# A change to a kernel

A Trainium2 kernel in raw Bass. Each change is traced through the code before it is run; then its result is given, and at the end why.

## The inputs

From the reference program:

~~~python
kernel_name = 'mk_gnn_ffn_d2_gnn_r8_9b8a14'
~~~

The reference program's inputs, by name, type and shape:

~~~text
x: float32 [1250, 512]
src: int32 [40000]
dst: int32 [40000]
L0_gnn_Ws_self: float32 [3, 512, 512]
L0_gnn_Ws_neigh: float32 [3, 512, 512]
L0_gnn_bs: float32 [3, 512]
L0_ffn_gate_w: float32 [16, 512]
L0_ffn_expert_bias: float32 [16]
L0_ffn_shared_gate_up: float32 [1024, 512]
L0_ffn_shared_down: float32 [512, 512]
L0_ffn_expert_gate_up: float32 [16, 1024, 512]
L0_ffn_expert_down: float32 [16, 512, 512]
L1_gnn_norm1_g: float32 [512]
L1_gnn_norm1_b: float32 [512]
L1_gnn_norm2_g: float32 [512]
L1_gnn_norm2_b: float32 [512]
L1_gnn_W_conv: float32 [512, 512]
L1_gnn_b_conv: float32 [512]
L1_gnn_Wq: float32 [512, 512]
L1_gnn_Wk: float32 [512, 512]
L1_gnn_Wv: float32 [512, 512]
L1_gnn_Wo: float32 [512, 512]
L1_gnn_proj: float32 [256, 64]
L1_ffn_input_patterns: float32 [256, 512]
L1_ffn_process_input_weights: float32 [1024, 256]
L1_ffn_process_values: float32 [1024, 256]
L1_ffn_output_input_weights: float32 [256, 256]
L1_ffn_output_patterns: float32 [256, 512]
~~~

## The kernel

This version passes the check below. Parts that the changes do not touch are left out, as marked.

~~~python
from contextlib import ExitStack
import concourse.bass as bass
import concourse.mybir as mybir
F32 = mybir.dt.float32
F32R = mybir.dt.float32r
BF16 = mybir.dt.bfloat16
FP16 = mybir.dt.float16
I32 = mybir.dt.int32
U32 = mybir.dt.uint32
ALU = mybir.AluOpType
ACT = mybir.ActivationFunctionType
AX = mybir.AxisListType
N_TOK, D = 1250, 512
TP = 125
NT = N_TOK // TP
KD = D // 128
# ... lines 17 to 20 left out
RUNS = ECH // RUN
WIN = 40
KEYS = NT * WIN
PASSES = -(-N_TOK // WIN)
# ... lines 25 to 27 left out
STATIC_RUNS = RUNS - 1
STEPS = 104
N_GNN = 3
NORM_EPS = 1e-5
N_EXP, TOP_K, D_FF = 16, 3, 512
HF = D_FF // 2
SLOTS = 128
UNIT = 32
PER_BLOCK = SLOTS // UNIT
MAX_UNITS = (N_TOK * TOP_K + N_EXP * (2 * UNIT - 1)) // UNIT
# ... lines 38 to 44 stand in the diff
DENSE_TILES = -(-N_DENSE // TP)
K_EPS = 1e-6
N_PROC, D_PV, K_PROC = 1024, 256, 128
# ... lines 48 to 55 left out
    def up(self):
        self.n += 1
        return 1
def build(nc, a):
    with ExitStack() as ctx:
        def sb(name, shape, dt=F32):
            return ctx.enter_context(nc.sbuf_tensor("sb_" + name, shape, dt))[:]
        def sem(name):
            return ctx.enter_context(nc.semaphore(name))
        def sb_twice(name, shape):
            with nc.sbuf_tensor("sb_" + name, shape, F32) as plain:
                first = plain[:]
            return first, sb(name + "_r", shape, F32R)
        x_res = sb("x_res", [TP, NT, D])
# ... lines 70 to 73 left out
        htok, htok_r = sb_twice("htok", [TP, NT, D])
# ... lines 75 to 78 left out
        z_reg, z_reg_r = sb_twice("z_reg", [128, NT * D])
        w_reg, w_reg_r = sb_twice("w_reg", [128, 2, 6 * 1024])
        w_conv_flat = w_conv.rearrange("p k n -> p (k n)")
        blk = sb("blk", [128, 3584])
# ... lines 83 to 98 left out
        more_i = sb("more_i", [TP, 1], I32)
        base_i = sb("base_i", [1, RUNS + 1], I32)
        turn_i = sb("turn_i", [1, PASSES], I32)
        win_at = sb("win_at", [TP, 3])
# ... lines 103 to 112 stand in the diff
        n_unit_i = sb("n_unit_i", [128, N_EXP], I32)
        n_unit_f = sb("n_unit_f", [128, N_EXP])
        whole_i = sb("whole_i", [128, N_EXP], I32)
        base_f = sb("base_f", [128, N_EXP])
        one16 = sb("one16", [128, N_EXP])
# ... lines 118 to 126 stand in the diff
        dst_i = z_reg[0:TP, ECH:2 * ECH].bitcast(I32)
        tile_i = z_reg[0:TP, 2 * ECH:3 * ECH].bitcast(I32)
# ... lines 129 to 140 left out
        first_dst, base = (w_conv_flat[0:TP, 1600 + n * RUNS:1600 + (n + 1) * RUNS] for n in range(2))
# ... lines 142 to 154 left out
        node_row = blk[0:TP, 2560:3584].rearrange("p (r d) -> p r d", d=D)
        normed = w_reg[0:TP, 1, 0:4 * D].rearrange("p (r n) -> p r n", r=4)
        HALF_T = NT // 2
        z_hi_rows = [z_reg_r[0:TP, i * D:(i + 1) * D] for i in range(NT)]
# ... lines 159 to 166 stand in the diff
            return v.rearrange("p (t n) -> p t n", t=NT)
        aff, score, hot, prod = (by_tile(small(n)) for n in (0, 1, 2, 3))
        ones_hot = [by_tile(small(4 + k)) for k in range(TOP_K)]
        exp_iota, rank = by_tile(small(7)), by_tile(small(8))
        top8 = small(9)[:, 0:8 * NT].rearrange("p (t n) -> p t n", t=NT)
        top8_i = small(10)[:, 0:8 * NT].bitcast(U32).rearrange("p (t n) -> p t n", t=NT)
        top8_f = small(11)[:, 0:8 * NT].rearrange("p (t n) -> p t n", t=NT)
        sel_aff = small(12)[:, 0:TOP_K * NT].rearrange("p (t n) -> p t n", t=NT)
# ... lines 175 to 180 stand in the diff
        work = htok_flat[0:1, 1536:]
        vals = work[:, 0:4 * N_EXP].rearrange("p (v n) -> p v n", v=4)
        NUMBER, WHOLE, REST, FIRST = range(4)
# ... lines 184 to 187 left out
        turn_vals = work[:, 736:736 + 8 * N_TURNS * N_EXP].rearrange("p (t v n) -> p t v n", v=4, n=N_EXP)
        turn_iota = work[:, 3040:3040 + N_TURNS]
        pairs_i = work[:, 3076:3077].bitcast(I32)
        in_pairs, blocks_in, blocks_to, to_need = (work[:, 3080 + n * N_TURNS:3080 + (n + 1) * N_TURNS] for n in range(4))
# ... lines 192 to 198 stand in the diff
        shared_steps = [(o, w, f) for o, w in TOK_CHUNKS for f in range(KD)]
        xg = blk[:, 0:512]
        xgT = blk[:, 512:1024].rearrange("p (k n) -> p k n", k=KD)
        hid = blk[:, 1024:1536]
# ... lines 203 to 210 stand in the diff
            return w_reg[:, slot, :] if slot < LAST_SLOT else hT_conv[:, 0:6 * 1024]
        def expert_views(slot):
# ... lines 213 to 219 stand in the diff
        attn = blk[:, 1536:2560].rearrange("p (t d) -> p t d", d=D)
        projT = blk[:, 2560:2816]
        kv = blk[:, 2816:3076].rearrange("p (r m d) -> p r m d", r=2, m=2)
        mean_w = blk[0:TP, 3076:3201]
# ... lines 224 to 249 left out
        scale = DH ** -0.25
# ... lines 251 to 260 left out
        rest = htok_flat[:, 0:2048].rearrange("p (r n) -> p r n", r=2)
# ... lines 262 to 278 left out
        ld_edges, ld_x, ld_w0, ld_w1, ld_router = (sem("ld_" + n) for n in ("edges", "x", "w0", "w1", "router"))
        ld_shared_up, ld_shared_down = (sem("ld_shared_" + n) for n in ("up", "down"))
        ld_up = [sem(f"ld_slot{n}_up") for n in range(3)]
        ld_down = [sem(f"ld_slot{n}_down") for n in range(3)]
# ... lines 283 to 290 stand in the diff
            sem(n) for n in ("edge_pool", "edge_vec", "dst_turned", "runs_spread"))
        IDENT, IOTAS, WIN_IOTA, TURNS, A_ZERO = 2, 4, 5, 7, 8
        CONSTS, DST_F, NEG_LO, KEY0, REACH, KEY = 5, 6, 7, 8, 11, 13
        lo_squared, lo_ready, hot_ready, adj_mm, adj_added = (
            sem(n) for n in ("lo_squared", "lo_ready", "hot_ready", "adj_mm", "adj_added"))
        adj_whole, above_seen, flag_mm, flag_ready = (
            sem(n) for n in ("adj_whole", "above_seen", "flag_mm", "flag_ready"))
        deg_mm, deg_in, deg_turned, self_in, bias_added = (
            sem(n) for n in ("deg_mm", "deg_in", "deg_turned", "self_in", "bias_added"))
        ln_moments, ln_std, ln_out = (sem(n) for n in ("ln_moments", "ln_std", "ln_out"))
        turned, hT_in = sem("turned"), sem("hT_in")
        z_mm, z_hi, z_lo = (sem(n) for n in ("z_mm", "z_hi", "z_lo"))
        counts_in, half_mm = (sem(n) for n in ("counts_in", "half_mm"))
# ... lines 304 to 310 stand in the diff
        gate_mm, up_mm, sil_ready, hid_s_ready, down_mm, x_shared = (
            sem(n) for n in ("gate_mm", "up_mm", "sil_ready", "hid_s_ready", "down_mm", "x_shared"))
        s_pass, s_idx, s_col, s_row, s_out = (
# ... lines 314 to 321 stand in the diff
        XN_COEF = KD + 1
        DIAG_MM, KM_MM, KMAX_TURNED, K_BIAS_MM = 1, 9, 10, 11
        MEAN_W, HALF, V_ONES, DIAG, KM_READ, K_MAX8, K_DIAG, K_BIAS = 1, 4, 5, 6, 14, 15, 17, 19
        head_pe, head_vec, head_act = (sem("head_" + n) for n in ("pe", "vec", "act"))
# ... lines 326 to 328 left out
        at_turned, attnT_in, ha_mm, ha_in, shifted = (
            sem(n) for n in ("at_turned", "attnT_in", "ha_mm", "ha_in", "shifted"))
        conv_added, y_ready, mean_mm, centered, squared, var_mm, var_std, scaled_vec, scaled_pool, x_two = (
            sem(n) for n in ("conv_added", "y_ready", "mean_mm", "centered", "squared", "var_mm",
                             "var_std", "scaled_vec", "scaled_pool", "x_two"))
        ia_mm, ia_in, chosen_pool, proc_mm, acts_in = (
            sem(n) for n in ("ia_mm", "ia_in", "chosen_pool", "proc_mm", "acts_in"))
        thr_guess, thr_refined, thr_final, counted_a, counted_b, counted_c = (
            sem(n) for n in ("thr_guess", "thr_refined", "thr_final", "counted_a", "counted_b", "counted_c"))
        neg_ready, bad_ready, bad_mm, bad_in, exp_ready = (
            sem(n) for n in ("neg_ready", "bad_ready", "bad_mm", "bad_in", "exp_ready"))
# ... lines 340 to 348 left out
        def tile(i):
            return slice(i * TP, (i + 1) * TP)
        def vec_moments(e, n, i):
            e.bn_stats(stats[:, i, :], x_res[:, i, :]).then_inc(v_own, v.up())
            e.wait_ge(v_own, v.n)
            e.bn_aggr(mv[:, i, :], stats[:, i, :]).then_inc(ln_moments, 1)
# ... lines 355 to 357 left out
        def vec_rstd(e, n, i):
            e.wait_ge(ln_std, n * NT + i + 1)
            e.reciprocal(rstd[:, i:i + 1], rstd[:, i:i + 1]).then_inc(v_own, v.up())
            rstd_step[i] = v.n
        def vec_normed(e, n, i, out):
            e.wait_ge(v_own, rstd_step[i])
            e.tensor_scalar(out, x_res[:, i, :], mv[:, i, 0:1], rstd[:, i:i + 1],
                            ALU.subtract, ALU.mult).then_inc(ln_out, 1)
# ... lines 366 to 375 left out
        def every(t, first, gap):
            i, rest = divmod(t - first, gap)
# ... lines 378 to 382 left out
        def counts_at(l, n):
            at = (count_ring if l < N_GNN else conv_ring)
            return at[n % len(at)].rearrange("p (s n) -> p s n", s=HALF_T)
        FIRST_LN, FIRST_Z = 4, 10
        def of_tiles(t, s, first=0, last=NT):
            return [first + t - s] if 0 <= t - s < last - first else []
        v, g_ = Count(), Count()
# ... lines 390 to 394 left out
        def turn_of(e, turn):
            return e.bass.s_assert_within(
                turn, 0, PASSES - 1,
                skip_runtime_bounds_check_because="there are PASSES turns at most")
        def run_of(e, run):
            return e.bass.s_assert_within(
                run, 0, RUNS - 1,
                skip_runtime_bounds_check_because="the loop ends before RUNS")
        def unit_of(e, u):
# ... lines 404 to 409 stand in the diff
            return from_table(e, T_VALUE * NUMBER + kind, turn, 0, N_EXP - 1)
        def whole_of(e, turn):
            return from_table(e, T_VALUE * WHOLE + T_A, turn, 1, (N_TOK + UNIT) // SLOTS)
        def rest_of(e, kind, turn):
            return from_table(e, T_VALUE * REST + kind, turn, 1, PER_BLOCK)
        def first_of(e, kind, turn):
# ... lines 416 to 421 stand in the diff
            return (e.value_load(tab_i[0:1, T_TURNS:T_TURNS + 1], min_val=2, max_val=N_EXP),
                    e.value_load(tab_i[0:1, T_END:T_END + 1], min_val=3, max_val=N_TURNS - 1))
# ... lines 424 to 429 left out
        def sync(e):
            e.dma_start(src_i, a["src"]).then_inc(ld_edges, 16)
            e.dma_start(dst_i, a["dst"]).then_inc(ld_edges, 16)
            e.dma_start(x_res[0:112], x_dram[0:112]).then_inc(ld_x, 16)
            e.dma_start(x_res[112:TP], x_dram[112:TP]).then_inc(ld_x, 16)
            e.dma_start(blk[0:TP, 0:N_GNN * D], a["L0_gnn_bs"].partition_broadcast(TP)).then_inc(ld_w0, 16)
            e.dma_start(w_flat[:, 0:2 * KD * D], a["w_gnn"][:, 0:2 * KD * D]).then_inc(ld_w0, 16)
            e.dma_start(w_flat[:, 2 * KD * D:], a["w_gnn"][:, 2 * KD * D:]).then_inc(ld_w1, 16)
# ... lines 438 to 442 left out
            for i in range(NT):
                e.wait_ge(ln_out, NT + i + 1)
                e.dma_start(rows_dram[tile(i), :], normed[:, i % 4, :]).then_inc(rows_stored[i % 4], 16)
            for n in range(4):
# ... lines 447 to 458 stand in the diff
                    for kind, slot in ((T_A, a_slots[j]), (T_B, LAST_SLOT)):
                        x = number_of(e, kind, pair * 2 + j)
                        free = 2 * j + (2 if kind == T_B else 1)
                        e.wait_ge(slot_free, pair * 4 + free)
                        sync_weights(e, x, slot)
            turns, end = turns_of(e)
            with e.Fori(turns, end) as turn:
                x = number_of(e, T_B, turn)
                free = from_table(e, T_NEED, turn, 4, 3 * N_TURNS)
# ... lines 468 to 480 stand in the diff
                e.dma_start(rows3[:, n, :], a[name].partition_broadcast(TP)).then_inc(ld_norms, 16)
            e.wait_ge(y_ready, NT)
            e.dma_start(w_reg[:, 0, KD * D:], a["w_last"][:, KD * D:]).then_inc(ld_last, 16)
            e.wait_ge(z_mm, 4 * NT)
            e.dma_start(w_conv_flat, a["w_values"]).then_inc(ld_values, 16)
            e.wait_ge(neigh_mm, 4 * NT)
            e.dma_start(w_oi_flat, a["w_oi"]).then_inc(ld_values, 16)
            for i in range(NT):
# ... lines 489 to 513 stand in the diff
            e.affine_select(out=ident, in_=ident, compare_op=ALU.not_equal, fill=1.0, base=0, pattern=[[-1, 128]],
                            channel_multiplier=1).then_inc(edge_pool, 1)
            e.iota(neg_iota, [[-1, TP]], base=0, channel_multiplier=0,
# ... lines 517 to 521 left out
            e.memset(turn_i, 0).then_inc(edge_pool, 1)
            e.wait_ge(edge_pool, TURNS - 1)
# ... lines 524 to 532 stand in the diff
            e.wait_ge(route_pool, BEFORE - 1)
            e.affine_select(out=before, in_=before, compare_op=ALU.is_gt, fill=0.0, base=0, pattern=[[1, TP]],
# ... lines 535 to 577 stand in the diff
                e.tensor_tensor(x_res[:, i, :], x_res[:, i, :], rows3[:, 2, :], ALU.add).then_inc(shifted, 1)
            e.wait_ge(scaled_vec, 1)
            e.wait_ge(squared, NT)
            for i in range(1, NT, 2):
                e.tensor_tensor(htok[:, i, :], htok[:, i, :], sc2, ALU.mult).then_inc(scaled_pool, 1)
# ... lines 583 to 585 left out
            for i in range(NT):
# ... lines 587 to 592 left out
                e.tensor_tensor(rest[:, i % 2, :], below[:, i % 2, :], acts[:, i, :], ALU.mult).then_inc(chosen_pool, 1)
        def act_z_hi(e, l, i, b):
            e.wait_ge(z_mm, l * NT + i + 1)
            e.copy(z_hi_rows[i], psum[0:TP, b, :]).then_inc(z_hi, 1)
        def act_counts(e, l, i):
            for h in range(2):
# ... lines 599 to 604 left out
                e.copy(counts_at(l, n), adj[:, h * HALF_T:(h + 1) * HALF_T, tile(i)]).then_inc(counts_in, 1)
        def act_self(e, i):
            e.wait_ge(self_mm, i + 1)
            e.copy(self_view(i), psum[0:TP, 5, 0:KD * TP].rearrange("p (k n) -> p k n", k=KD)).then_inc(self_in, 1)
            e.copy(self_tail[:, i, :], psum[0:TP, 5, KD * TP:D]).then_inc(self_in, 1)
# ... lines 610 to 615 left out
        def act_copy_rows(e, g):
            e.wait_ge(s_xt, g + 2)
            e.copy(xgT.rearrange("p k n -> p (k n)"), psum[:, 0, :]).then_inc(s_xe, 1)
        def act_block(e, g, unit):
            for h in range(2):
                e.wait_ge(s_gu, g * 2 + h + 1)
# ... lines 622 to 644 stand in the diff
        def act_exp(e, i):
            e.wait_ge(neg_ready, i + 1)
# ... lines 647 to 649 left out
        def act_bad(e, i):
            e.wait_ge(bad_mm, i + 1)
            e.copy(bad_i[:, i:i + 1], psum[0:1, 0, 0:1]).then_inc(bad_in, 1)
# ... lines 653 to 657 left out
        def act_projected(e, n):
            if n < 4:
                e.wait_ge(qkv_mm, n + 1)
                e.mul(qk[n // 2][:, 2 * (n % 2):2 * (n % 2) + 2, :].rearrange("p f n -> p (f n)"),
                      psum[:, n, :], scale).then_inc(qk_in, 1)
# ... lines 663 to 686 left out
        def scalar(e):
            e.wait_ge(edge_vec, NEG_LO)
            e.wait_ge(edge_pool, IOTAS)
            for t in range(STEPS):
                if t < STATIC_RUNS:
                    if t >= 2:
                        e.wait_ge(lo_ready, t - 1)
                    for j in range(3):
                        c = RUN * t + j
                        e.activation(sq_lo[t % 2][:, j, :], neg_iota, ACT.Square, bias=neg_lo[:, c:c + 1],
                                     scale=-1.0).then_inc(lo_squared, 1)
                if 1 <= t <= STATIC_RUNS:
# ... lines 699 to 702 left out
                    e.activation(hot_lo[r % 2][:, 0:3, :], sq_lo[r % 2], ACT.Relu, bias=1.0,
                                 scale=-1.0).then_inc(lo_ready, 1)
# ... lines 705 to 722 left out
            for n, (o, w) in enumerate(TOK_CHUNKS):
                e.wait_ge(deg_mm, 1)
                e.copy(deg_row[:, o:o + w], psum[0:1, n, 0:w]).then_inc(deg_in, 1)
            for l in range(N_GNN):
# ... lines 727 to 731 left out
                for t in range(NT + after):
# ... lines 733 to 739 left out
                        act_turned(e, i, 7, None if l == N_GNN - 1 else ACT.Relu)
                    if l == N_GNN - 1:
# ... lines 742 to 751 stand in the diff
                e.copy(logits_t[:, o:o + w], psum[0:N_EXP, c % 2, 0:w]).then_inc(route_act, 1)
            e.wait_ge(route_pe, LOGITS_TURNED)
            e.activation(aff, psum[0:TP, 1, 0:NT * N_EXP].rearrange("p (t n) -> p t n", t=NT),
                         ACT.Sigmoid).then_inc(route_act, 1)
            for n in range(len(shared_steps)):
# ... lines 757 to 778 stand in the diff
                    act_std(e, 2, i)
                if t == NT:
# ... lines 781 to 790 left out
            e.wait_ge(bn_var, XN_COEF)
            for k in range(2, KD):
# ... lines 793 to 799 stand in the diff
                for h in of_tiles(t, 1, 0, HEADS):
                    act_head_products(e, h)
# ... lines 802 to 811 left out
            for i in range(4):
                e.wait_ge(ha_mm, i + 1)
                e.copy(h_attn[:, i, :], psum[0:TP, 2 + i, :]).then_inc(ha_in, 1)
# ... lines 815 to 856 left out
            for t in range(EARLY, NT + 5):
# ... lines 858 to 877 left out
                for i in of_tiles(t, 3):
# ... lines 879 to 882 left out
                    e.activation(agg[:, i % 2, :], psum[0:TP, 3, 0:D_PV], ACT.Copy,
                                 scale=w_inv[:, i:i + 1]).then_inc(agg_in, 1)
# ... lines 885 to 924 left out
        def vec_turn_values(e):
# ... lines 926 to 940 left out
            e.wait_ge(route_pool, TURN_IOTA)
# ... lines 942 to 950 left out
        def vec_table(e):
            e.wait_ge(v_own, v.n)
            e.tensor_reduce(turns_f.rearrange("p v t -> p t v"), turn_vals, AX.X, ALU.add).then_inc(v_own, v.up())
            e.tensor_scalar(pairs_i, kind_scan[:, 0, N_EXP - 1:], 1.0, None, ALU.add).then_inc(v_own, v.up())
            e.wait_ge(v_own, v.n)
            e.tensor_scalar(turns_f[:, WHOLE:REST + 1, :], turns_f[:, WHOLE:REST + 1, :], 1.0, None,
                            ALU.max).then_inc(v_own, v.up())
            e.tensor_scalar(turns_f[:, FIRST, :], turns_f[:, FIRST, :], float(DUMMY), None, ALU.add).then_inc(v_own, v.up())
# ... lines 959 to 964 stand in the diff
            two = tab_f[:, T_TURNS:T_TURNS + 1]
            e.tensor_scalar(two, tab_f[:, T_PAIRS:T_PAIRS + 1], 2.0, None, ALU.mult).then_inc(v_own, v.up())
# ... lines 967 to 976 left out
            e.tensor_tensor(blocks_in, blocks_in, turns_f[:, REST, T_B:T_B + N_TURNS], ALU.add).then_inc(v_own, v.up())
            e.memset(in_pairs, 1.0).then_inc(v_own, v.up())
            e.wait_ge(v_own, v.n)
# ... lines 980 to 985 stand in the diff
            for h in range(2):
                e.wait_ge(s_sil, g * 2 + h + 1)
# ... lines 988 to 995 left out
            e.wait_ge(s_ht, g * 2 + 2)
            e.tensor_copy(hidT[:, 0, :], psum[:, 3, 0:128]).then_inc(s_he, 2)
# ... lines 998 to 1014 stand in the diff
            for k in range(KD):
                e.bn_stats(bst[:, k, c, :], hT[:, k, first * TP:last * TP]).then_inc(v_own, v.up())
        def vec_head_features(e, h):
# ... lines 1018 to 1024 left out
            e.scalar_tensor_tensor(q_bias[:, :, h], diag[:, 0, :, h], -1.0, q_max[:, :, h], ALU.mult,
                                   ALU.subtract).then_inc(head_vec, 1)
# ... lines 1027 to 1043 left out
        def vec_convolved(e, i):
            e.wait_ge(neigh_mm, 3 * NT + i + 1)
            total = psum[0:TP, 6 + i % 2, :]
# ... lines 1047 to 1121 left out
        def vector(e):
# ... lines 1123 to 1162 left out
            for t in range(STATIC_RUNS + 2):
# ... lines 1164 to 1173 left out
                if t >= 2:
                    r = t - 2
                    at = e.value_load(base_i[0:1, r:r + 1], min_val=0, max_val=N_TOK - WIN)
# ... lines 1177 to 1193 left out
            turns = e.value_load(more_i[0:1, 0:1], min_val=1, max_val=PASSES)
            with e.Fori(0, turns) as turn:
                first = e.value_load(turn_i[0:1, bass.ds(turn_of(e, turn), 1)], min_val=0, max_val=STATIC_RUNS)
                with e.Fori(first, RUNS) as run:
                    done = turn * RUNS + run
# ... lines 1199 to 1222 left out
                    at = e.value_load(base_i[0:1, RUNS:RUNS + 1], min_val=0, max_val=N_TOK - WIN)
# ... lines 1224 to 1247 left out
            for l in range(N_GNN):
# ... lines 1249 to 1257 left out
                else:
                    for t in range(NT + 3):
# ... lines 1260 to 1266 left out
                        for i in of_tiles(t, 1):
                            e.wait_ge(x_gnn, i + 1)
                            vec_moments(e, 1, i)
                        for i in of_tiles(t, 0):
# ... lines 1271 to 1277 stand in the diff
            e.wait_ge(route_act, AFF)
            e.wait_ge(ld_router, 32)
            e.tensor_tensor(score, aff, bias16.unsqueeze(1).to_broadcast([TP, NT, N_EXP]), ALU.add).then_inc(v_own, v.up())
# ... lines 1281 to 1289 left out
            e.wait_ge(route_pool, TOK_IOTAS)
# ... lines 1291 to 1360 left out
            for i in range(NT):
                e.wait_ge(down_mm, i + 1)
                e.tensor_tensor(x_res[:, i, :], x_res[:, i, :], psum[0:TP, 2 + i % 6, :], ALU.add).then_inc(x_shared, 1)
            e.wait_ge(down_mm, NT)
            turns, end = turns_of(e)
            with e.Fori(0, turns) as turn:
                g, rest_b = block_at(e, turn), rest_of(e, T_B, turn)
                vec_rest(e, rest_b, g)
                g = g + rest_b
                whole, rest_a = whole_of(e, turn), rest_of(e, T_A, turn)
                with e.Fori(0, whole) as i:
                    vec_block(e, g + i)
                vec_rest(e, rest_a, g + whole)
            with e.Fori(turns, end) as turn:
# ... lines 1375 to 1383 stand in the diff
                    e.memset(mean_w, 1.0 / N_TOK).then_inc(prep_vec, 1)
                    e.memset(half, 0.0).then_inc(prep_vec, 1)
# ... lines 1386 to 1638 left out
        def pe_busy(e, b, operand, n, rows=128):
            for _ in range(n):
                e.matmul(psum[0:rows, b, :], ident[0:rows, 0:rows], operand, start=True, stop=True)
        def pe_features(e, n, h, b):
            rows = slice(64 * (h % 2), 64 * (h % 2) + 64)
# ... lines 1644 to 1675 left out
        def tensor(e):
# ... lines 1677 to 1703 left out
            turns = e.value_load(more_i[0:1, 0:1], min_val=1, max_val=PASSES)
            with e.Fori(0, turns) as turn:
                first = e.value_load(turn_i[0:1, bass.ds(turn_of(e, turn), 1)], min_val=0, max_val=STATIC_RUNS)
                with e.Fori(first, RUNS) as run:
                    done = turn * RUNS + run
# ... lines 1709 to 1805 left out
            turns, end = turns_of(e)
            with e.Fori(0, pairs) as pair:
                for j in range(2):
                    turn = pair * 2 + j
                    g, rest_b = block_at(e, turn), rest_of(e, T_B, turn)
# ... lines 1811 to 1813 left out
                    whole, rest_a = whole_of(e, turn), rest_of(e, T_A, turn)
# ... lines 1815 to 1978 left out
def host_arrays(inputs):
# ... lines 1980 to 1986 left out
    out["w_shared"] = np.concatenate([by_blocks(g["L0_ffn_shared_gate_up"].T), by_blocks(g["L0_ffn_shared_down"].T)],
                                     axis=1)
# ... lines 1989 to 2017 left out
~~~

## The check

Each version is built for the chip and then run in the instruction-level simulator with its race detector on. The run must end, and the outputs must be finite and agree with the reference within bounds. A version can fail by a data race, a semaphore race, a deadlock, NaN or inf, wrong values, a read of memory that it has not written, or a refusal by the build. The simulator fills memory that was never written with NaN and refuses most reads of bytes that still belong to an earlier tile.

## Change 1, to the kernel above

~~~diff
--- before.py
+++ after.py
@@ -38,7 +38,6 @@
 DUMMY = MAX_UNITS
 UNITS = MAX_UNITS + 2 * PER_BLOCK
 N_SLOTS = UNITS * UNIT
-FILL_FROM = N_TOK * TOP_K // SLOTS * SLOTS
 N_TURNS = N_EXP + 2
 W_UP = KD * 2 * D_FF
 HEADS, DH, M_FEAT, N_DENSE = 8, 64, 256, 256
@@ -103,10 +102,9 @@
         win_key = sb("win_key", [TP, 3, RUN])
         gate_w = sb("gate_w", [128, KD, N_EXP])
         bias16 = sb("bias16", [TP, N_EXP])
-        gating = sb("gating", [TP, NT, TOP_K])
-        slot_i = sb("slot_i", [TP, TOP_K, NT], I32)
+        tok_gate = sb("tok_gate", [TP, NT, TOP_K, 2], I32)
+        gating = tok_gate.bitcast(F32)[:, :, :, 1]
         list_i = sb("list_i", [TP, NT, TOP_K], I32)
-        tok_id = sb("tok_id", [TP, NT], I32)
         picked = sb("picked", [TP, NT, N_EXP], BF16)
         before = sb("before", [TP, TP], BF16)
         ones_b = sb("ones_b", [TP, 128], BF16)
@@ -118,9 +116,9 @@
         sil, sil_r = sb_twice("sil", [128, 2, 418])
         n1 = sb("n1", [128, 2, KD])
         psum = ctx.enter_context(nc.psum_tensor("psum", [128, 8, 512], F32))
-        rows_dram = nc.dram_tensor("rows", [N_TOK, D], F32).ap()
-        list_dram = nc.dram_tensor("slot_tokens", [N_SLOTS, 1], I32).ap()
-        outs_dram = nc.dram_tensor("slot_outs", [N_SLOTS, D], F32).ap()
+        rows_dram = nc.dram_tensor("rows", [N_TOK + UNIT, D], F32).ap()
+        sums_dram = nc.dram_tensor("token_sums", [N_TOK + UNIT, D], F32).ap()
+        list_dram = nc.dram_tensor("slot_tokens", [N_SLOTS, 2], I32).ap()
         x_dram = a["x"].rearrange("(t p) d -> p t d", p=TP)
         o_dram = a["out"].rearrange("(t p) d -> t p d", p=TP)
         src_i = z_reg[0:TP, 0:ECH].bitcast(I32)
@@ -159,8 +157,9 @@
         z_lo_rows = [htok_r[:, i, :] for i in range(NT)]
         count_ring = [hT_conv_r[0:TP, KD * N_TOK + n * HALF_T * TP:KD * N_TOK + (n + 1) * HALF_T * TP] for n in range(3)]
         rt = blk[0:TP, 16:16 + 2400]
-        zero_list = blk[:, 2600:2600 + N_SLOTS // 128].bitcast(I32)
-        zero_rows = blk[:, 2660:3172]
+        empty_list = blk[:, 2600:2600 + 2 * N_SLOTS // 128].bitcast(I32)
+        empty_pairs = empty_list.rearrange("p (c o) -> p c o", o=2)
+        zero_rows = blk[0:UNIT, 2700:3212]
         def small(n, w=N_EXP * NT):
             return rt[:, n * w:(n + 1) * w]
         def by_tile(v):
@@ -175,6 +174,7 @@
         denom = small(12)[:, 40:40 + NT]
         slot_f = small(13)[:, 0:TOP_K * NT].rearrange("p (t n) -> p t n", t=NT)
         unit_i = small(14)[:, 0:TOP_K * NT].bitcast(I32).rearrange("p (t n) -> p t n", t=NT)
+        slot_i = small(14)[:, 80:80 + TOP_K * NT].bitcast(I32).rearrange("p (k t) -> p k t", k=TOP_K)
         unit_f = small(14)[:, 40:40 + TOP_K * NT].rearrange("p (t n) -> p t n", t=NT)
         logits_t = htok_flat[0:N_EXP, 0:N_TOK]
         hid_s = z_reg[:, 0:KD * N_TOK].rearrange("p (k n) -> p k n", k=KD)
@@ -192,7 +192,8 @@
         T_A, T_B = 0, N_TURNS
         T_VALUE, T_BLOCK, T_NEED, T_PAIRS, T_TURNS, T_END = (
             2 * N_TURNS, 8 * N_TURNS, 9 * N_TURNS, 10 * N_TURNS, 10 * N_TURNS + 1, 10 * N_TURNS + 2)
-        TAB = T_END + 1
+        T_LAST_REST, T_LAST_UNIT, T_LAST_ADDED = (T_END + 1 + n * N_TURNS for n in range(3))
+        TAB = T_LAST_ADDED + N_TURNS
         tab_f = work[:, 3200:3200 + TAB]
         turns_f = tab_f[:, 0:8 * N_TURNS].rearrange("p (v t) -> p v t", v=4)
         tab_i = blk[0:1, 3230:3230 + TAB].bitcast(I32)
@@ -203,8 +204,15 @@
         hidT = blk[:, 1536:2048].rearrange("p (k n) -> p k n", k=KD)
         silg = blk[:, 2048:2560].rearrange("p (h n) -> p h n", h=2)
         y_blk = blk[:, 2560:3072]
-        idx_all = blk[:, 3072:3072 + UNITS - PER_BLOCK + 1].bitcast(I32)
-        idx = blk[:, 3228:3229].bitcast(I32)
+        SPANS = UNITS - PER_BLOCK + 1
+        slot_pairs, unit_pairs = (w_conv_flat[:, at:at + 2 * n] for at, n in ((1144, SPANS), (1456, UNITS)))
+        slot_tok, unit_tok = (v.bitcast(I32).rearrange("p (u o) -> p u o", o=2)[:, :, 0] for v in (slot_pairs, unit_pairs))
+        slot_gate, unit_gate = (v.rearrange("p (u o) -> p u o", o=2)[:, :, 1] for v in (slot_pairs, unit_pairs))
+        unit_row = w_conv_flat[:, 1772:1772 + UNITS].bitcast(I32)
+        quarter = w_conv_flat[:, 1930:1931]
+        idx, to_idx = (blk[:, n:n + 1].bitcast(I32) for n in (3228, 3229))
+        y_units_a, y_units_b, y_unit = z_reg[:, 0:512], z_reg[:, 512:1024], z_reg[:, 1024:1152]
+        sum_quarters = sums_dram.rearrange("t (c n) -> (t c) n", c=PER_BLOCK)
         LAST_SLOT = 2
         a_slots = (1, 0)
         def expert_slot(slot):
@@ -213,7 +221,6 @@
             w = expert_slot(slot)
             return (w[:, 0:W_UP].rearrange("p (k n) -> p k n", k=KD),
                     w[:, W_UP:].rearrange("p (k n) -> p k n", k=KD))
-        ring = z_reg[0:TP, :].rearrange("p (r n) -> p r n", n=D)
         w_q, w_k, w_v = (w_reg[:, 1, n * 2048:(n + 1) * 2048].rearrange("p (k n) -> p k n", k=KD) for n in range(3))
         w_o = w_reg[:, 0, 0:2048].rearrange("p (k n) -> p k n", k=KD)
         rows3 = blk[0:TP, 0:1536].rearrange("p (m d) -> p m d", d=D)
@@ -283,8 +290,8 @@
         ld_wconv, ld_qkv, ld_wo, ld_proj, ld_norms, ld_last, ld_values = (
             sem("ld_" + n) for n in ("wconv", "qkv", "wo", "proj", "norms", "last", "values"))
         rows_stored = [sem(f"rows_stored{n}") for n in range(4)]
-        list_zeroed, outs_filled, list_scattered = (sem(n) for n in ("list_zeroed", "outs_filled", "list_scattered"))
-        ld_take = [sem(f"ld_take{r}") for r in range(NT)]
+        list_zeroed, sums_begun, list_scattered = (sem(n) for n in ("list_zeroed", "sums_begun", "list_scattered"))
+        ld_sums = [sem(f"ld_sums{i}") for i in range(NT)]
         out_stored = sem("out_stored")
         v_own, g_own = (sem(n) for n in ("vector_own", "pool_own"))
         edge_pool, edge_vec, dst_turned, runs_spread = (
@@ -304,7 +311,7 @@
         self_mm, neigh_mm, self_added, node_sum, x_gnn = (
             sem(n) for n in ("self_mm", "neigh_mm", "self_added", "node_sum", "x_gnn"))
         route_pool, route_pe, route_act, route_vec = (sem("route_" + n) for n in ("pool", "pe", "act", "vec"))
-        TOK_IOTAS, TURN_IOTA, BEFORE = 2, 3, 5
+        LIST_IOTA, TOK_IOTAS, TURN_IOTA, BEFORE = 1, 3, 4, 6
         LOGITS_TURNED, RANKS = 4, 5
         AFF = 4
         FILLS, ONES, PICKED, RANK_READ, SLOT, LIST, TABLE = 2, 4, 5, 6, 9, 10, 11
@@ -314,8 +321,8 @@
             sem(n) for n in ("gather_may_go", "idx_in", "idx_column", "rows_in", "block_out"))
         s_xt, s_xe, s_gu, s_sil, s_hid, s_ht, s_he, s_dn, s_y = (sem(n) for n in (
             "x_turned", "x_copied", "gate_up", "silu", "hidden", "hid_turned", "hid_copied", "down", "block_y"))
-        slot_free, stored, experts_over, take_added = (
-            sem(n) for n in ("slot_free", "blocks_stored", "experts_over", "take_added"))
+        slot_free, stored, experts_over, s_to_col = (
+            sem(n) for n in ("slot_free", "blocks_stored", "experts_over", "to_column"))
         qkv_mm, qk_in, v_in, sq_ready = (sem(n) for n in ("qkv_mm", "qk_in", "v_in", "sq_ready"))
         prep_pe, prep_vec, bn_var, bn_std, xn_ready = (
             sem(n) for n in ("prep_pe", "prep_vec", "bn_var", "bn_std", "xn_ready"))
@@ -404,6 +411,10 @@
             return e.bass.s_assert_within(
                 u, 0, DUMMY + PER_BLOCK,
                 skip_runtime_bounds_check_because="the experts' units are MAX_UNITS at most, and a dummy's behind them")
+        def unit_col(e, i):
+            return e.bass.s_assert_within(
+                i * 128, 0, (PER_BLOCK - 1) * 128,
+                skip_runtime_bounds_check_because="an expert has PER_BLOCK units at most behind its blocks")
         def from_table(e, column, turn, low, high):
             return e.value_load(tab_i[0:1, bass.ds(turn + column, 1)], min_val=low, max_val=high)
         def number_of(e, kind, turn):
@@ -416,6 +427,9 @@
             return from_table(e, T_VALUE * FIRST + kind, turn, 0, DUMMY)
         def block_at(e, turn):
             return from_table(e, T_BLOCK, turn, 0, N_SLOTS // UNIT + 2 * N_TURNS)
+        def last_of(e, turn):
+            return (from_table(e, T_LAST_REST, turn, 1, PER_BLOCK), from_table(e, T_LAST_ADDED, turn, 0, N_SLOTS // UNIT + 2 * N_TURNS),
+                    from_table(e, T_LAST_UNIT, turn, 0, DUMMY + PER_BLOCK))
         def pairs_of(e):
             return e.value_load(tab_i[0:1, T_PAIRS:T_PAIRS + 1], min_val=1, max_val=N_EXP // 2)
         def turns_of(e):
@@ -447,12 +461,11 @@
                 e.wait_ge(rows_stored[n], 16 * len(range(n, NT, 4)))
             e.wait_ge(turned, 4 * NT)
             e.wait_ge(route_vec, TABLE)
-            e.wait_ge(outs_filled, 16)
+            e.wait_ge(list_zeroed, 3 * 16)
             e.sem_inc(s_xt, 1)
             e.sem_inc(s_hid, 2)
             e.sem_inc(s_he, 2)
             e.sem_inc(s_y, 1)
-            e.sem_inc(s_out, 16)
             pairs = pairs_of(e)
             with e.Fori(0, pairs) as pair:
                 for j in range(2):
@@ -468,13 +481,14 @@
                 e.wait_ge(slot_free, free)
                 sync_weights(e, x, LAST_SLOT)
             e.dma_start(w_reg[:, 1, :], a["w_qkv"]).then_inc(ld_qkv, 16)
+            e.wait_ge(stored, 1)
+            for i in range(NT):
+                e.dma_start(x_res[:, i, :], sums_dram[tile(i), :]).then_inc(ld_sums[i], 16)
             e.wait_ge(experts_over, 1)
-            e.wait_ge(stored, 1)
             for h in range(2):
                 e.dma_start(projT[h * 64:h * 64 + 64, :], a["projT"]).then_inc(ld_proj, 16)
             e.dma_start(n1[:, 0, :], a["L1_gnn_norm1_g"]).then_inc(ld_proj, 16)
             e.dma_start(n1[:, 1, :], a["L1_gnn_norm1_b"]).then_inc(ld_proj, 16)
-            e.wait_ge(take_added, TOP_K * NT)
             e.dma_start(w_conv_flat, a["L1_gnn_W_conv"]).then_inc(ld_wconv, 16)
             e.dma_start(w_reg[:, 0, 0:KD * D], a["w_last"][:, 0:KD * D]).then_inc(ld_wo, 16)
             for n, name in enumerate(("L1_gnn_b_conv", "L1_gnn_norm2_g", "L1_gnn_norm2_b")):
@@ -489,25 +503,34 @@
                 e.wait_ge(x_last, i + 1)
                 e.dma_start(o_dram[i], x_res[:, i, :]).then_inc(out_stored, 16)
             e.wait_ge(out_stored, 16 * NT)
-        def pool_take(e, i):
-            for k in range(TOP_K):
-                n = i * TOP_K + k
-                r = n % NT
-                if n >= NT:
-                    e.wait_ge(take_added, n - NT + 1)
-                e.indirect_dma_start(
-                    ring[:, r, :], None, outs_dram,
-                    bass.IndirectOffsetOnAxis(ap=slot_i[:, k, i:i + 1], axis=0)).then_inc(ld_take[r], 16)
-        def pool_gather(e, g, unit, rows):
-            e.tensor_copy(idx, idx_all[:, bass.ds(unit_of(e, unit), 1)]).then_inc(s_col, 1)
+        def pool_gather(e, g, unit):
+            e.wait_ge(s_xt, g + 1)
+            e.tensor_copy(idx, slot_tok[:, bass.ds(unit_of(e, unit), 1)]).then_inc(s_col, 1)
             e.wait_ge(s_col, g + 1)
             e.sem_inc(s_pass, 1)
-            e.indirect_dma_start(xg[0:rows], None, rows_dram,
-                                 bass.IndirectOffsetOnAxis(ap=idx[0:rows], axis=0)).then_inc(s_row, 16)
-        def pool_rest(e, rest, g, unit):
+            e.indirect_dma_start(xg, None, rows_dram, bass.IndirectOffsetOnAxis(ap=idx, axis=0)).then_inc(s_row, 16)
+        def pool_add(e, n, done, unit):
+            e.wait_ge(s_y, done)
+            e.wait_ge(s_out, n * 16 + 16)
+            e.tensor_copy(to_idx, slot_tok[:, bass.ds(unit_of(e, unit), 1)]).then_inc(s_to_col, 2)
+            e.wait_ge(s_to_col, n * 2 + 2)
+            e.sem_inc(s_pass, 1)
+            e.indirect_dma_start(sums_dram, bass.IndirectOffsetOnAxis(ap=to_idx, axis=0), y_blk, None,
+                                 compute_op=ALU.add).then_inc(s_out, 16)
+        def pool_rest_gathers(e, rest, g, unit, behind):
             with e.Fori(0, rest) as i:
-                e.wait_ge(s_xt, g + i + 1)
-                pool_gather(e, g + i, unit + i, UNIT)
+                last = (i + PER_BLOCK + 1 - rest) >> (PER_BLOCK.bit_length() - 1)
+                pool_gather(e, g + i + 1, unit + i + 1 + last * (behind - unit - rest))
+        def pool_rest_adds(e, rest, n, first, y):
+            with e.Fori(0, rest) as i:
+                e.wait_ge(s_y, n + i + 1)
+                e.wait_ge(s_out, (n + i) * 16 + 16)
+                e.tensor_copy(to_idx, unit_row[:, bass.ds(unit_of(e, first + i), 1)]).then_inc(s_to_col, 1)
+                e.tensor_copy(y_unit, y[:, bass.ds(unit_col(e, i), 128)]).then_inc(s_to_col, 1)
+                e.wait_ge(s_to_col, (n + i) * 2 + 2)
+                e.sem_inc(s_pass, 1)
+                e.indirect_dma_start(sum_quarters, bass.IndirectOffsetOnAxis(ap=to_idx, axis=0), y_unit, None,
+                                     compute_op=ALU.add).then_inc(s_out, 16)
         def gpsimd(e):
             e.memset(ident, 0.0).then_inc(edge_pool, 1)
             e.wait_ge(edge_pool, 1)
@@ -524,9 +547,11 @@
             e.memset(turn_i[:, 0:1], STATIC_RUNS).then_inc(edge_pool, 1)
             e.memset(a_reg[:, A_ROW * NT // 2:], 0.0).then_inc(edge_pool, 1)
             e.wait_ge(node_sum, 3 * NT)
+            e.iota(empty_pairs[:, :, 0], [[0, N_SLOTS // 128]], base=PER_BLOCK * N_TOK,
+                   channel_multiplier=1).then_inc(route_pool, 1)
             e.iota(exp_iota, [[0, NT], [1, N_EXP]], base=0, channel_multiplier=0,
                    allow_small_or_imprecise_dtypes=True).then_inc(route_pool, 1)
-            e.iota(tok_id, [[TP, NT]], base=0, channel_multiplier=1).then_inc(route_pool, 1)
+            e.iota(tok_gate[:, :, :, 0], [[TP, NT], [0, TOP_K]], base=0, channel_multiplier=1).then_inc(route_pool, 1)
             e.iota(turn_iota, [[1, N_TURNS]], base=1, channel_multiplier=0,
                    allow_small_or_imprecise_dtypes=True).then_inc(route_pool, 1)
             e.memset(before, 1.0).then_inc(route_pool, 1)
@@ -535,43 +560,57 @@
                             channel_multiplier=-1).then_inc(route_pool, 1)
             e.wait_ge(route_vec, LIST)
             e.wait_ge(route_pool, TOK_IOTAS)
-            e.wait_ge(list_zeroed, 16)
+            e.wait_ge(list_zeroed, 3 * 16)
             for i in range(NT):
                 for k in range(TOP_K):
                     e.indirect_dma_start(
                         list_dram, bass.IndirectOffsetOnAxis(ap=list_i[:, i, k:k + 1], axis=0),
-                        tok_id[:, i:i + 1], None).then_inc(list_scattered, 16)
+                        tok_gate[:, i, k, :], None).then_inc(list_scattered, 16)
             e.wait_ge(list_scattered, 16 * NT * TOP_K)
             for n in range(4):
                 e.wait_ge(rows_stored[n], 16 * len(range(n, NT, 4)))
-            e.wait_ge(outs_filled, 16)
+            by_slot = list_dram.rearrange("(p c) o -> p (c o)", p=UNIT)
+            for j in range(PER_BLOCK):
+                part = slice(j * UNIT, (j + 1) * UNIT)
+                e.dma_start(slot_pairs[part].bitcast(I32), by_slot[:, 2 * j:2 * (j + SPANS)]).then_inc(s_idx, 16)
+            for j in range(PER_BLOCK):
+                part = slice(j * UNIT, (j + 1) * UNIT)
+                e.dma_start(unit_pairs[part].bitcast(I32), by_slot).then_inc(s_idx, 16)
+                e.memset(quarter[part], float(j)).then_inc(g_own, g_.up())
             e.wait_ge(route_vec, TABLE)
-            for j in range(PER_BLOCK):
-                e.dma_start(idx_all[j * UNIT:(j + 1) * UNIT, :],
-                            list_dram.rearrange("(p c) o -> p (c o)", p=UNIT)[:, j:j + UNITS - PER_BLOCK + 1]).then_inc(s_idx, 16)
-            e.memset(xg, 0.0).then_inc(g_own, g_.up())
             turns, end = turns_of(e)
+            e.wait_ge(s_idx, 2 * PER_BLOCK * 16)
             e.wait_ge(g_own, g_.n)
-            e.wait_ge(s_idx, 16 * PER_BLOCK)
+            pool_gather(e, 0, first_of(e, T_B, 0))
+            e.tensor_scalar(unit_row, unit_tok, float(PER_BLOCK), quarter, ALU.mult, ALU.add).then_inc(g_own, g_.up())
+            e.memset(y_blk, 0.0).then_inc(g_own, g_.up())
+            e.wait_ge(g_own, g_.n)
+            e.indirect_dma_start(sum_quarters, bass.IndirectOffsetOnAxis(ap=unit_row[:, DUMMY:DUMMY + 1], axis=0),
+                                 y_blk[:, 0:128], None, compute_op=ALU.add).then_inc(s_out, 16)
+            e.wait_ge(down_mm, NT)
+            e.memset(y_units_a, 0.0).then_inc(g_own, g_.up())
+            e.wait_ge(g_own, g_.n)
             with e.Fori(0, turns) as turn:
-                g, rest_b = block_at(e, turn), rest_of(e, T_B, turn)
-                pool_rest(e, rest_b, g, first_of(e, T_B, turn))
+                g, rest_b, first_b, first_a = block_at(e, turn), rest_of(e, T_B, turn), first_of(e, T_B, turn), first_of(e, T_A, turn)
+                pool_rest_gathers(e, rest_b, g, first_b, first_a)
+                e.wait_ge(sums_begun, NT * 16)
+                last_rest, last_added, last_unit = last_of(e, turn)
+                pool_rest_adds(e, last_rest, last_added, last_unit, y_units_a)
+                pool_rest_adds(e, rest_b, g + 1, first_b, y_units_b)
                 g = g + rest_b
-                unit, whole, rest_a = first_of(e, T_A, turn), whole_of(e, turn), rest_of(e, T_A, turn)
+                whole, rest_a, next_b = whole_of(e, turn), rest_of(e, T_A, turn), first_of(e, T_B, turn + 1)
                 with e.Fori(0, whole) as i:
-                    e.wait_ge(s_xt, g + i + 1)
-                    pool_gather(e, g + i, unit + i * PER_BLOCK, SLOTS)
-                pool_rest(e, rest_a, g + whole, unit + whole * PER_BLOCK)
+                    unit = first_a + i * PER_BLOCK
+                    pool_gather(e, g + i + 1, unit + PER_BLOCK)
+                    pool_add(e, g + i + 1, g + i + 2, unit)
+                pool_rest_gathers(e, rest_a, g + whole, first_a + whole * PER_BLOCK, next_b)
+            g = block_at(e, turns)
+            last_rest, last_added, last_unit = last_of(e, turns)
+            pool_rest_adds(e, last_rest, last_added, last_unit, y_units_a)
             with e.Fori(turns, end) as turn:
-                pool_rest(e, rest_of(e, T_B, turn), block_at(e, turn), first_of(e, T_B, turn))
-            total = block_at(e, end)
-            e.wait_ge(s_xt, total + 1)
-            e.sem_inc(s_pass, 1)
-            pool_gather(e, total, DUMMY, UNIT)
-            e.wait_ge(stored, 1)
-            e.wait_ge(down_mm, NT)
-            for i in range(NT):
-                pool_take(e, i)
+                g, rest_b, first_b = block_at(e, turn), rest_of(e, T_B, turn), first_of(e, T_B, turn)
+                pool_rest_gathers(e, rest_b, g, first_b, first_of(e, T_B, turn + 1))
+                pool_rest_adds(e, rest_b, g + 1, first_b, y_units_b)
             e.wait_ge(ld_norms, 3 * 16)
             for i in range(NT):
                 e.wait_ge(ln_out, 2 * NT + i + 1)
@@ -622,23 +661,20 @@
                 e.activation(silg[:, h, :], psum[:, 1 + h, 0:HF], ACT.Silu).then_inc(s_sil, 1)
             act_copy_rows(e, g + 1)
             e.wait_ge(s_dn, g + 1)
-            e.wait_ge(s_out, g * 16 + 16)
-            e.copy(y_blk, psum[:, 5, :]).then_inc(s_y, 1)
-            e.wait_ge(s_y, g + 2)
-            e.dma_start(outs_dram[bass.ds(unit_of(e, unit) * UNIT, SLOTS), :], y_blk).then_inc(s_out, 16)
-        def act_unit(e, g, unit):
+            e.wait_ge(s_out, g * 16 + 32)
+            e.activation(y_blk, psum[:, 5, :], ACT.Copy, scale=slot_gate[:, bass.ds(unit_of(e, unit), 1)]).then_inc(s_y, 1)
+        def act_unit(e, g, unit, i, y, others):
             e.wait_ge(s_gu, g * 2 + 2)
             e.activation(silg[:, 0, 0:128], psum[:, 1, 0:128], ACT.Silu).then_inc(s_sil, 2)
             act_copy_rows(e, g + 1)
             e.wait_ge(s_dn, g + 1)
-            e.wait_ge(s_out, g * 16 + 16)
-            e.copy(y_blk[:, 0:128], psum[:, 5, 0:128]).then_inc(s_y, 1)
-            e.wait_ge(s_y, g + 2)
-            e.dma_start(outs_dram[bass.ds(unit_of(e, unit) * UNIT, UNIT), :].rearrange("t (c n) -> c t n", c=KD),
-                        y_blk[:, 0:128]).then_inc(s_out, 16)
-        def act_rest(e, rest, g, unit):
+            if others is not None:
+                e.wait_ge(s_out, others)
+            e.activation(y[:, bass.ds(unit_col(e, i), 128)], psum[:, 5, 0:128], ACT.Copy,
+                         scale=unit_gate[:, bass.ds(unit_of(e, unit), 1)]).then_inc(s_y, 1)
+        def act_rest(e, rest, g, unit, y, others=None):
             with e.Fori(0, rest) as i:
-                act_unit(e, g + i, unit + i)
+                act_unit(e, g + i, unit + i, i, y, others)
         def act_signs(e, i, t, done):
             e.activation(junk[:, 0 if t >= NT else 1, :], acts[:, i, :], ACT.Sign, bias=thr[:, i:i + 1], scale=-1.0,
                          accum_out=cnt[:, i:i + 1]).then_inc(done, 1)
@@ -742,10 +778,10 @@
                         for i in of_tiles(t, 2):
                             act_std(e, 1, i)
             e.wait_ge(route_vec, 1)
-            e.dma_start(list_dram.rearrange("(p c) o -> p (c o)", p=128), zero_list).then_inc(list_zeroed, 16)
+            e.dma_start(list_dram.rearrange("(p c) o -> p (c o)", p=128), empty_list).then_inc(list_zeroed, 16)
             e.wait_ge(route_vec, 2)
-            e.dma_start(outs_dram[FILL_FROM:, :].rearrange("(b p) d -> p b d", p=SLOTS),
-                        zero_rows.unsqueeze(1).to_broadcast([128, (N_SLOTS - FILL_FROM) // SLOTS, D])).then_inc(outs_filled, 16)
+            e.dma_start(rows_dram[N_TOK:, :], zero_rows).then_inc(list_zeroed, 16)
+            e.dma_start(sums_dram[N_TOK:, :], zero_rows).then_inc(list_zeroed, 16)
             e.wait_ge(x_gnn, NT)
             for c, (o, w) in enumerate(TOK_CHUNKS):
                 e.wait_ge(route_pe, c + 1)
@@ -757,22 +793,26 @@
                 act_silu(e, n)
             e.wait_ge(route_vec, TABLE)
             e.wait_ge(down_mm, NT)
-            e.wait_ge(x_shared, NT)
-            e.wait_ge(outs_filled, 16)
+            for i in range(NT):
+                e.wait_ge(x_shared, i + 1)
+                e.dma_start(sums_dram[tile(i), :], x_res[:, i, :]).then_inc(sums_begun, 16)
+            e.wait_ge(list_zeroed, 3 * 16)
+            e.wait_ge(s_idx, 2 * PER_BLOCK * 16)
             act_copy_rows(e, 0)
             turns, end = turns_of(e)
             with e.Fori(0, turns) as turn:
                 g, rest_b = block_at(e, turn), rest_of(e, T_B, turn)
-                act_rest(e, rest_b, g, first_of(e, T_B, turn))
+                act_rest(e, rest_b, g, first_of(e, T_B, turn), y_units_b)
                 g = g + rest_b
                 unit, whole, rest_a = first_of(e, T_A, turn), whole_of(e, turn), rest_of(e, T_A, turn)
                 with e.Fori(0, whole) as i:
                     act_block(e, g + i, unit + i * PER_BLOCK)
-                act_rest(e, rest_a, g + whole, unit + whole * PER_BLOCK)
+                act_rest(e, rest_a, g + whole, unit + whole * PER_BLOCK, y_units_a)
             with e.Fori(turns, end) as turn:
-                act_rest(e, rest_of(e, T_B, turn), block_at(e, turn), first_of(e, T_B, turn))
+                g = block_at(e, turn)
+                act_rest(e, rest_of(e, T_B, turn), g, first_of(e, T_B, turn), y_units_b, g * 16 + 32)
             total = block_at(e, end)
-            e.wait_ge(s_out, total * 16 + 16)
+            e.wait_ge(s_out, total * 16 + 32)
             e.sem_inc(stored, 1)
             for t in range(NT + 2):
                 for i in of_tiles(t, 0):
@@ -793,7 +833,6 @@
                 e.activation(hT[:, k, :], hT[:, k, :], ACT.Identity, bias=bsh[:, k:k + 1],
                              scale=bsc[:, k:k + 1]).then_inc(xn_ready, 1)
             e.wait_ge(prep_pe, DIAG_MM)
-            e.wait_ge(take_added, TOP_K * NT)
             for i in range(Z_BEFORE):
                 act_z_hi(e, 3, i, 6 + i % 2)
             for t in range(HEADS + 1):
@@ -959,6 +998,12 @@
             e.tensor_single_scalar(pairs_i, pairs_i, 1, ALU.arith_shift_right).then_inc(v_own, v.up())
             e.wait_ge(v_own, v.n)
             e.tensor_copy(tab_f[:, T_PAIRS:T_PAIRS + 1], pairs_i).then_inc(v_own, v.up())
+            e.memset(tab_f[:, T_LAST_REST:T_LAST_REST + 1], 1.0).then_inc(v_own, v.up())
+            e.memset(tab_f[:, T_LAST_UNIT:T_LAST_UNIT + 1], float(DUMMY)).then_inc(v_own, v.up())
+            of_a = slice(T_A, T_A + N_TURNS - 1)
+            e.tensor_copy(tab_f[:, T_LAST_REST + 1:T_LAST_REST + N_TURNS], turns_f[:, REST, of_a]).then_inc(v_own, v.up())
+            e.scalar_tensor_tensor(tab_f[:, T_LAST_UNIT + 1:T_LAST_UNIT + N_TURNS], turns_f[:, WHOLE, of_a], float(PER_BLOCK),
+                                   turns_f[:, FIRST, of_a], ALU.mult, ALU.add).then_inc(v_own, v.up())
             e.tensor_tensor(blocks_in, turns_f[:, WHOLE, T_A:T_A + N_TURNS], turns_f[:, REST, T_A:T_A + N_TURNS],
                             ALU.add).then_inc(v_own, v.up())
             e.wait_ge(v_own, v.n)
@@ -980,6 +1025,9 @@
             e.tensor_tensor_scan(blocks_to, in_pairs, blocks_in, 0.0, ALU.mult, ALU.add).then_inc(v_own, v.up())
             e.wait_ge(v_own, v.n)
             e.tensor_tensor(tab_f[:, T_BLOCK:T_BLOCK + N_TURNS], blocks_to, blocks_in, ALU.subtract).then_inc(v_own, v.up())
+            e.wait_ge(v_own, v.n)
+            e.scalar_tensor_tensor(tab_f[:, T_LAST_ADDED:T_LAST_ADDED + N_TURNS], tab_f[:, T_BLOCK:T_BLOCK + N_TURNS], 1.0,
+                                   tab_f[:, T_LAST_REST:T_LAST_REST + N_TURNS], ALU.add, ALU.subtract).then_inc(v_own, v.up())
             e.wait_ge(v_own, v.n)
             e.tensor_copy(tab_i, tab_f).then_inc(route_vec, 1)
         def vec_block(e, g):
@@ -998,17 +1046,12 @@
         def vec_rest(e, rest, g):
             with e.Fori(0, rest) as i:
                 vec_unit(e, g + i)
-        def vec_taken(e, i):
-            for k in range(TOP_K):
-                if k == 1 and i >= 1:
-                    vec_rstd(e, 2, i - 1)
-                    vec_normed(e, 2, i - 1, htok[:, i - 1, :])
-                n = i * TOP_K + k
-                r = n % NT
-                e.wait_ge(ld_take[r], 16 * (n // NT + 1))
-                e.wait_ge(take_added, n)
-                e.scalar_tensor_tensor(x_res[:, i, :], ring[:, r, :], gating[:, i, k:k + 1], x_res[:, i, :],
-                                       ALU.mult, ALU.add).then_inc(take_added, 1)
+        def vec_summed(e, i):
+            if i >= 1:
+                vec_rstd(e, 2, i - 1)
+                vec_normed(e, 2, i - 1, htok[:, i - 1, :])
+            e.wait_ge(ld_sums[i], 16)
+            vec_moments(e, 2, i)
         def vec_token_stats(e, c):
             first, last = STAT_TILES[c]
             e.wait_ge(hT_in, 4 * NT + last)
@@ -1271,7 +1314,11 @@
                             vec_node_sum(e, l, i)
                             e.wait_ge(node_sum, l * NT + i + 1)
                             e.tensor_tensor(x_res[:, i, :], x_res[:, i, :], node_row[:, i % 2, :], ALU.add).then_inc(x_gnn, 1)
-            e.memset(zero_list, 0).then_inc(route_vec, 1)
+            e.memset(empty_pairs[:, :, 1], 0).then_inc(v_own, v.up())
+            e.wait_ge(v_own, v.n)
+            e.wait_ge(route_pool, LIST_IOTA)
+            e.tensor_single_scalar(empty_pairs[:, :, 0], empty_pairs[:, :, 0], PER_BLOCK.bit_length() - 1,
+                                   ALU.arith_shift_right).then_inc(route_vec, 1)
             e.memset(zero_rows, 0.0).then_inc(route_vec, 1)
             e.memset(one16, 1.0).then_inc(route_vec, 1)
             e.memset(ones_b, 1.0).then_inc(route_vec, 1)
@@ -1375,9 +1422,7 @@
                 vec_rest(e, rest_of(e, T_B, turn), block_at(e, turn))
             e.wait_ge(x_shared, NT)
             for i in range(NT):
-                vec_taken(e, i)
-                e.wait_ge(take_added, TOP_K * (i + 1))
-                vec_moments(e, 2, i)
+                vec_summed(e, i)
                 if i == DENSE_TILES:
                     e.wait_ge(stored, 1)
                     e.wait_ge(experts_over, 1)
~~~

### Trace

1. Hunks, in order.
   - FILL_FROM is dropped; `tok_gate` [125,10,3,2] replaces gating and tok_id; slot_i moves to `small(14)[80:110]`.
   - rows and `token_sums` have 1282 rows; the list has 2 columns.
   - `empty_list` is blk 2600:2678, `zero_rows` blk 2700:3212 on 32 partitions.
   - The table gains three 18-entry columns (TAB 183 to 237).
   - slot/unit tables move into w_conv_flat 1144 to 1931; y_units and y_unit sit in z_reg 0:1152; ring is removed.
   - Semaphores: `sums_begun`, `ld_sums`, `s_to_col` come in; ld_take, take_added, outs_filled go; route_pool shifts by one.
   - Sync, Pool, ACT and Vector are rewritten: gathers run one ahead, expert outputs are gated on ACT and DMA-accumulated into `sums_dram`, and x_res is reloaded.

2. Constants. MAX_UNITS = (3750 + 16*63)//32 = 148, UNITS 156, N_SLOTS 4992, SPANS 153, DUMMY 148. `empty_list` has 2*39 = 78 columns. slot_pairs end at 1144+306 = 1450, unit_pairs at 1456+312 = 1768, unit_row at 1772+156 = 1928, quarter at 1931. tab_i ends at 3230+237 = 3467, under blk's 3584; tab_f at 3437, under work's 3584. slot_i ends at 110 of small(14)'s 160. No overlap among these; the left-out w_conv views cannot be judged.

3. Empty slots. Does a dummy name a valid row? The iota gives 5000+p, shifted right by 2: 1250 + p//4, so 1250..1281. Slot s is p*39+c over 128 partitions, so 156 successive slots share a row. `by_slot` over 32 partitions gives p*156+c, so partition p's dummies name row 1250+p. One unit therefore has 32 distinct rows. The zero DMAs write these rows of both DRAM tensors, and gate word 0 is zero.

4. Does the iota into blk 2600:2678 collide with `node_row`? Pool waits `node_sum` 30. Row 0 of node_row is last read for tile 8. At t = 9 Vector waits x_gnn 9 for its moments before `vec_node_sum` of tile 9, so that read has completed. Tile 9 uses columns 3072 up, which the iota does not touch; Vector's later zero_rows memset touches them after x_gnn 10. Closed.

5. route_pool: list iota 1, exp_iota 2, tok_gate iota 3, turn_iota 4, memset 5, affine_select 6. LIST_IOTA, TOK_IOTAS, TURN_IOTA, BEFORE are 1, 3, 4, 6, and `BEFORE - 1` covers the memset. route_vec still counts 1 and 2 for the two fills; the extra memset uses v_own with a wait.

6. Scatter and loads. Pool waits LIST, TOK_IOTAS and list_zeroed 48 before the pair scatter. The gate values are written in omitted Vector lines, whose order before LIST is not visible. After list_scattered 480, eight DMAs load the tables; Pool and ACT both wait `s_idx` 128. Part j of slot_pairs takes columns 2j to 2(j+153), at most 312. unit_row = token*4+j, below 2^24, exact in fp32.

7. Gathers. First gather 0 waits s_xt 1 (Sync). `pool_gather(g+1)` waits s_xt g+2, when block g is turned. With rest 3, last = (i+2)>>2 gives 0,0,1, so the third trip loads `unit+rest+behind-unit-rest = behind`. With rest 1, 4>>2 = 1; with rest 4, 1,2,3,4 over 4 gives 0,0,0,1. After the final whole block the gather names first_a+4*whole, the rest's start. In total total+1 gathers, matching the consumer's numbering.

8. s_out. The first dummy add gives 16. Turn 0: last_rest 1, last_added = 0+1-1 = 0, unit DUMMY; it waits s_y 1 and s_out 16, leaving 32. rest_b starts at n = 1: s_y 2 is block 0's result, s_out 32, s_to_col target 4. A whole block g adds as n = g+1 with s_y g+2 and leaves (g+1)*16+32. ACT's wait for block g is g*16+32: every earlier add. For a later turn, T_LAST_ADDED = block+1-last_rest, the delayed A units' n. At the end total*16+32 means all have landed. The counts agree.

9. Can ACT overwrite y_units while Pool copies? y_units_b has no own wait in the paired turns, but WHOLE is raised to at least 1, so an `act_block` in each turn waits for the rest_b adds. y_units_a is rewritten only after the next turn's act_block, whose s_out covers last_rest's adds, issued before rest_b's. The tail loop passes `g * 16 + 32`. Pool's own memset of y_units_a precedes its first add, before any act_block passes. ACT and Pool both wait down_mm NT, so hid_s in z_reg is dead.

10. Does this cycle? Pool's rest_b gathers need PE turns only; ACT's units need no add; Pool's adds then need s_y. The whole-block act waits on those adds, and Pool issues them before its whole loop. Rest_a gathers need no add either. The tail: Pool adds the last A units before its loop, which is what ACT's first tail wait needs. No cycle.

11. Accumulation hazards. The Trainium skill's DMA page says repeated destination indices within one DMA keep one addend, and that accumulates next to other accesses lose writes. Each add waits for the preceding s_out, and sums_begun 160 precedes the first add into token rows. Within one expert tokens are distinct. A padding block at DUMMY repeats rows 1250 up four times, but adds gate 0 times finite values to rows never read back into x_res. Harmless to x_res.

12. s_y: Sync's single increment and ACT's share it. ACT's first follows s_xt 1, a gather and PE work, so Pool's wait for 1 might in principle meet either. Sync posts s_y just after s_xt; the PE lines that wait for s_y are omitted. Pool's later waits need the totals, which include Sync's.

13. Reload. Sync waits `stored`, which follows all adds, and these follow the stores that read x_res. Vector waits ld_sums[i] before moments. Pool's and ACT's removed take_added waits guarded ring and z_reg; stored covers their successors, and ACT itself waited s_out before act_z_hi. W_conv is loaded after stored, past every read of the tables in it.

14. Table writes. `turns_f` WHOLE, REST and FIRST are complete at the wait before T_PAIRS; T_BLOCK has its own new wait before T_LAST_ADDED, and another precedes tab_i. Index 17 is the highest used. Largest unit is 152, inside both 153 and 156 columns.

15. Operands: Pool touches SBUF only; ACT's gate is a [128,1] fp32 scale; accumulate goes through Pool's queue as the same DMA page requires. The product `last * (behind - unit - rest)` of register values is builder behaviour the lines do not show.

16. Forecast: no traced step fails. The riskiest access is ACT's unwaited write of y_units_b, closed by act_block's `e.wait_ge(s_out, g * 16 + 32)` with WHOLE at least 1. Residual risk sits in omitted w_conv views and the gate's ordering.

Verdict before the run: it passes the check (chance of passing: 71 in 100).

### Result

The version passed the check.

## Why change 1 passed

A near version failed with a data race:

~~~text
RaceCondition: Serialization hazard (Pool instruction with Q7 core 0 writing SBUF partitions 32-47 then Pool instruction with Q7 core 2 writing SBUF partitions 32-47): the earlier instruction is Pool instruction #57 and engine Pool is only synchronized with Pool instructions through #19 when the current instruction issues; two Q7 cores both reading, or both writing, the same 16 SBUF partitions at the same time can corrupt data and hang the Pool engine (seen on trn2 hardware). Make the Pool engine wait for the earlier instruction's completion before it issues the current one.
Earlier instruction:
[cut]
~~~

From that version to this one:

~~~diff
--- before.py
+++ after.py
@@ -467,5 +467,4 @@
             e.sem_inc(s_he, 2)
             e.sem_inc(s_y, 1)
-            e.sem_inc(s_out, 16)
             pairs = pairs_of(e)
             with e.Fori(0, pairs) as pair:
@@ -582,7 +581,11 @@
             turns, end = turns_of(e)
             e.wait_ge(s_idx, 2 * PER_BLOCK * 16)
+            e.wait_ge(g_own, g_.n)
             pool_gather(e, 0, first_of(e, T_B, 0))
+            e.tensor_scalar(unit_row, unit_tok, float(PER_BLOCK), quarter, ALU.mult, ALU.add).then_inc(g_own, g_.up())
+            e.memset(y_blk, 0.0).then_inc(g_own, g_.up())
             e.wait_ge(g_own, g_.n)
-            e.tensor_scalar(unit_row, unit_tok, float(PER_BLOCK), quarter, ALU.mult, ALU.add).then_inc(g_own, g_.up())
+            e.indirect_dma_start(sum_quarters, bass.IndirectOffsetOnAxis(ap=unit_row[:, DUMMY:DUMMY + 1], axis=0),
+                                 y_blk[:, 0:128], None, compute_op=ALU.add).then_inc(s_out, 16)
             e.wait_ge(down_mm, NT)
             e.memset(y_units_a, 0.0).then_inc(g_own, g_.up())
~~~

The easiest place to break is the start of the expert phase on Pool. For each `j` in 0 to 3, `e.memset(quarter[part], float(j)).then_inc(g_own, g_.up())` writes 32 partitions starting at 0, 32, 64 or 96. Q7 cores are counted from an operand's start partition, so the memset for `j` = 1 has core 0 on partitions 32-47.

`pool_gather(e, 0, ...)` then runs `e.tensor_copy(idx, ...)` over all 128 partitions, where core 2 writes 32-47. The message states the rule: two cores both writing the same 16 partitions at the same time is a hazard. The GPSIMD skill page adds that consecutive Pool instructions are no barrier between cores.

`e.wait_ge(g_own, g_.n)`, placed before that gather, makes Pool wait for all four memsets. The near version lacks this line there; its first `g_own` wait of this block follows the gather. Its message names exactly core 0 then core 2 on 32-47, with Pool synchronized only through #19. Likely #57 is the `j` = 1 memset and the later instruction the `idx` copy; the cut text does not name them.

The `unit_row` and `y_blk` writes start at partition 0 and span 128 partitions, as the copy does, so their cores agree.

The trace in hindsight. The forecast rests mainly on steps 8 to 10, whose counts for `s_out`, `s_y` and the two y_units buffers hold when recounted. The trace never asks which Q7 core writes which partitions, though four memsets at different start partitions sit just before a 128-partition copy. The risk shown by the near run is therefore left unclosed, and step 16 names another access as the riskiest. The pass settles, for the checker, the doubts of step 2 (other w_conv views), step 6 (gate order before LIST), step 12 (s_y at 1) and step 15 (the register product); steps 2, 6 and 12 rested on left-out lines, step 15 on builder behaviour. Chip behaviour was not run.

To carry over. When a change adds Pool writes to partition slices with different starts next to full-width Pool writes, count the Q7 cores from each operand's start partition and look for a completion wait between any two whose cores differ on the same 16 partitions.
